# A change to a kernel

A Trainium2 kernel in Tile. Each change is traced through the code before it is run; then its result is given, and at the end why.

## The inputs

From the reference program:

~~~python
kernel_name = 'mk_prb_d2_jaxref_r4_28a8d3'
~~~

The reference program's inputs, by name, type and shape:

~~~text
L0_attn_hidden_states: float32 [4, 512, 512]
L0_attn_position_ids: int32 [4, 512]
L0_attn_q_w: float32 [512, 512]
L0_attn_k_w: float32 [512, 512]
L0_attn_v_w: float32 [512, 512]
L0_attn_o_w: float32 [512, 512]
L0_attn_W1: float32 [32, 16, 16]
L0_attn_b1: float32 [32, 1, 16]
L0_attn_ttt_norm_weight: float32 [32, 16]
L0_attn_ttt_norm_bias: float32 [32, 16]
L0_attn_ttt_lr_weight: float32 [32, 1, 512]
L0_attn_ttt_lr_bias: float32 [32, 1]
L0_attn_learnable_token_idx: float32 [16]
L0_attn_post_norm_weight: float32 [512]
L0_attn_post_norm_bias: float32 [512]
L0_ffn_gate_w: float32 [1408, 512]
L0_ffn_up_w: float32 [1408, 512]
L0_ffn_down_w: float32 [512, 1408]
L0_ffn_gate_s: float32 [1408]
L0_ffn_up_s: float32 [1408]
L0_ffn_down_s: float32 [512]
L1_attn_W_DKV: float32 [512, 128]
L1_attn_b_DKV: float32 [128]
L1_attn_W_UK: float32 [128, 2048]
L1_attn_b_UK: float32 [2048]
L1_attn_W_UV: float32 [128, 2048]
L1_attn_b_UV: float32 [2048]
L1_attn_W_DQ: float32 [512, 384]
L1_attn_b_DQ: float32 [384]
L1_attn_W_UQ: float32 [384, 2048]
L1_attn_b_UQ: float32 [2048]
L1_attn_W_QR: float32 [128, 64]
L1_attn_W_KR: float32 [128, 64]
L1_attn_W_O: float32 [2048, 512]
L1_attn_b_O: float32 [512]
L1_ffn_gate_up_proj: float32 [4, 512, 1024]
L1_ffn_down_proj: float32 [4, 512, 512]
~~~

## The kernel

This version passes the check below.

~~~python
import math
from contextlib import ExitStack
from itertools import chain
import numpy as np
import concourse.bass as bass
import concourse.tile as tile
from concourse import mybir
from concourse.masks import make_identity
from concourse._compat import with_exitstack
F32 = mybir.dt.float32
AF = mybir.ActivationFunctionType
ALU = mybir.AluOpType
AX = mybir.AxisListType
PSUM = bass.MemoryType.PSUM
P = 128
B, L, HS = 4, 512, 512
NT = B * L
NC = HS // P
NH, HD, K = 32, 16, 16
NM = L // K
NG = 16
W2 = NG * HD
CH = 4
CT = CH * K
NCHUNK = NM // CH
CW = B * CT
NS = 8
RW = 2 * 64 + 4
START = 20.0
GAPS, LAST_GAPS = (11.0, 4.0, 8.0), (8.0, 2.0, 3.0)
TTT_EPS = 1e-6
LN_EPS = 1e-5
INTER = 1408
NI = INTER // P
H, D, KVC, QC, RD = 16, 128, 128, 384, 64
HALF = RD // 2
THETA = 10000.0
NHG = 4
HPG = H // NHG
KQ = P - HALF
E, EI = 4, 512
@with_exitstack
def trunk_kernel(ctx: ExitStack, tc: tile.TileContext, a: dict, out: bass.AP):
    nc = tc.nc
    const = ctx.enter_context(tc.tile_pool(name="const", bufs=1))
    def load(pool, name, shape, src=None, eng=None):
        t = pool.tile(shape, F32, tag=name, name=name)
        (eng or nc.sync).dma_start(out=t, in_=a[name] if src is None else src)
        return t
    ident = const.tile([P, P], F32, tag="ident", name="ident")
    make_identity(nc, ident)
    eps_ln = const.tile([P, 1], F32, tag="eps_ln", name="eps_ln")
    nc.vector.memset(eps_ln, LN_EPS)
    dram = ctx.enter_context(tc.tile_pool(name="dram", bufs=1, space=bass.MemoryType.DRAM))
    yd = dram.tile([B, L, HS], F32, tag="yd", name="yd")
    xe_d = dram.tile([2 * NCHUNK, P, NC, E, 32], F32, tag="xe_d", name="xe_d")
    bo = const.tile([P, HS], F32, tag="bo", name="bo")
    eps_ttt = const.tile([P, 1], F32, tag="eps_ttt", name="eps_ttt")
    nc.vector.memset(eps_ttt, TTT_EPS)
    def rows_of(ap, b):
        return ap[b].rearrange("(j e) d -> j e d", e=E)
    with ExitStack() as px:
        one = px.enter_context(tc.tile_pool(name="b_one", bufs=1))
        wk = px.enter_context(tc.tile_pool(name="b_wk", bufs=2))
        ps_pj = px.enter_context(tc.tile_pool(name="b_pspj", bufs=2, space=PSUM))
        ps_ff = px.enter_context(tc.tile_pool(name="b_psff", bufs=2, space=PSUM))
        ps_dn = px.enter_context(tc.tile_pool(name="b_psdn", bufs=1, space=PSUM))
        ps_st = px.enter_context(tc.tile_pool(name="b_psst", bufs=1, space=PSUM))
        quarters = [slice(32 * q, 32 * q + 32) for q in range(4)]
        def mm(out, lhsT, rhs, start=True, stop=True):
            nc.tensor.matmul(out, lhsT=lhsT, rhs=rhs, start=start, stop=stop, skip_group_check=True)
        def psum():
            return ps_pj.tile([P, 512], F32, tag="pj", name="pj")
        xTs, xns = {}, {}
        def load_rows(t, src, ch, u):
            for b2 in range(2):
                nc.sync.dma_start(
                    out=t[b2 * CT : (b2 + 1) * CT, :], in_=src[2 * u + b2, ch * CT : (ch + 1) * CT, :]
                )
        def row_norm(dst, src, nm):
            st = wk.tile([P, 6], F32, tag="ln_st", name=f"ln_st{nm}")
            mv = wk.tile([P, 2], F32, tag="ln_mv", name=f"ln_mv{nm}")
            nc.vector.bn_stats(out=st, in_=src)
            nc.vector.bn_aggr(out=mv, in_=st)
            rs = wk.tile([P, 1], F32, tag="ln_rs", name=f"ln_rs{nm}")
            nc.scalar.activation(rs, mv[:, 1:2], AF.Sqrt, bias=eps_ln, scale=1.0)
            nc.vector.reciprocal(rs, rs)
            nc.vector.tensor_scalar(dst, src, mv[:, 0:1], rs, ALU.subtract, ALU.mult)
        def transposed(src):
            pt = psum().rearrange("p (c t) -> p c t", c=NC)
            for c in range(NC):
                nc.tensor.transpose(pt[:, c, :], src[:, c * P : (c + 1) * P], ident)
            return pt
        def norm_rows(ch):
            for u in range(2):
                xt = wk.tile([P, HS], F32, tag="xt", name=f"xt{ch}_{u}", bufs=4)
                load_rows(xt, a["x"], ch, u)
                row_norm(xt, xt, f"{ch}_{u}")
                xns[ch, u] = xt
        def norm_turn(ch):
            xTs[ch] = wk.tile([P, NC, CW], F32, tag="xT", name=f"xT{ch}", bufs=3)
            for u in range(2):
                nc.scalar.copy(xTs[ch][:, :, u * P : (u + 1) * P], transposed(xns.pop((ch, u))))
                yield 0.6
        norm_rows(0)
        wk_w = load(one, "wk", [P, NC, HS], a["wk"].rearrange("(c p) o -> p c o", p=P))
        wv_w = load(one, "wv", [P, NC, HS], a["wv"].rearrange("(c p) o -> p c o", p=P))
        def by_head(name):
            return a[name].rearrange("(al r) (be bp h d) -> al r be bp h d", al=4, be=4, bp=2, h=2)[:, 0, :, 0]
        row = {nm: wk.tile([P, HS], F32, tag="yf", name=f"row_{nm}", bufs=4)[:1] for nm in ("gamma", "beta", "dsc", "small")}
        rows_small = row["small"][:, : P + K]
        for name in ("gamma", "beta"):
            nc.scalar.dma_start(
                out=row[name].rearrange("o (be al x) -> o be al x", be=NC, al=4),
                in_=by_head(name).rearrange("al be h d -> be al (h d)").unsqueeze(0),
            )
        nc.scalar.dma_start(out=rows_small[:, :P], in_=a["lrb"].rearrange("p o -> o p"))
        nc.scalar.dma_start(out=rows_small[:, P:], in_=a["tok"].unsqueeze(0))
        bones = load(one, "bones", [P, P], eng=nc.scalar)
        m2 = load(one, "m2", [P, 2], eng=nc.scalar)
        gamma_row = wk.tile([P, HS], F32, tag="xr", name="gamma_row")
        gbeta_row = one.tile([P, HS], F32, tag="gbeta_row", name="gbeta_row")
        lrw = load(one, "lrw", [P, NC, P], a["lrw"].rearrange("(c p) m -> p c m", p=P))
        wq_w = load(one, "wq", [P, NC, HS], a["wq"].rearrange("(c p) o -> p c o", p=P))
        one_row = one.tile([1, P], F32, tag="one_row", name="one_row")
        nc.vector.memset(one_row, 1.0)
        def spread_row(dst, src):
            pr = psum()[:, : src.shape[-1]]
            mm(pr, one_row, src)
            nc.vector.tensor_copy(dst, pr)
        spread_row(gamma_row, row["gamma"])
        spread_row(gbeta_row, row["beta"])
        lrb = one.tile([P, P + K], F32, tag="lrb", name="lrb")
        spread_row(lrb, rows_small)
        tok = lrb[:, P:]
        sel8 = one.tile([NS, P], F32, tag="sel8", name="sel8")
        tok8 = one.tile([NS, 2, 4, HD], F32, tag="tok8", name="tok8")
        for h in range(2):
            r = slice(4 * h, 4 * h + 4)
            nc.gpsimd.dma_start(
                out=sel8[r], in_=a["bones"].rearrange("(be h r) p -> h be r p", be=4, h=2)[h, :, 0]
            )
            for j, name in enumerate(("gamma", "b1")):
                nc.gpsimd.dma_start(out=tok8[r, j], in_=by_head(name)[:, :, h].rearrange("al be d -> be al d"))
        w0 = one.tile([P, NC, HD], F32, tag="w0", name="w0")
        for al in range(4):
            for h in range(2):
                src = a["W1"].rearrange("p (be bp h d) -> p be bp h d", be=4, bp=2, h=2)
                p0 = 32 * al + 16 * h
                nc.gpsimd.dma_start(out=w0[p0 : p0 + 16], in_=src[32 * al : 32 * al + 16, :, 0, h, :])
        cmask = load(one, "cmask", [P, 2, K], eng=nc.gpsimd)
        tinv = load(one, "tinv", [P, K], eng=nc.gpsimd)
        by_tok = one.tile([P, 2, 4, HD], F32, tag="by_tok", name="by_tok")
        nc.vector.tensor_mul(gbeta_row, gbeta_row, gamma_row)
        nc.vector.tensor_sub(wv_w, wk_w, wv_w)
        nc.vector.tensor_mul(wv_w, wv_w, gamma_row.unsqueeze(1).to_broadcast([P, NC, HS]))
        lrb_s = one.tile([P, NS, 4], F32, tag="lrb_s", name="lrb_s")
        nc.vector.tensor_copy(lrb_s, lrb[:, :P].rearrange("p (al r) -> p r al", r=32)[:, :NS, :])
        for _ in norm_turn(0):
            pass
        rows_d = [dram.tile([CH, NS, K, B, RW], F32, tag=f"rows{ch}", name=f"rows{ch}") for ch in range(NCHUNK)]
        z_d = [dram.tile([NC * P, B, CT], F32, tag=f"z{ch}", name=f"z{ch}") for ch in range(NCHUNK)]
        k1, q1, rows = {}, {}, {}
        def features(ch, w, got, tag, bufs):
            t = got[ch] = wk.tile([P, NC, CW], F32, tag=tag, name=f"{tag}_{ch}", bufs=bufs)
            for be in range(NC):
                pp = psum()[:, :CW]
                for c in range(NC):
                    mm(pp, w[:, c, be * P : (be + 1) * P], xTs[ch][:, c, :], c == 0, c == NC - 1)
                nc.scalar.copy(t[:, be, :], pp)
                yield 1.72
        def keys(ch):
            return features(ch, wk_w, k1, "k1", 2)
        def queries(ch):
            return features(ch, wq_w, q1, "q1", 3)
        def token_tile(ch, u):
            t = wk.tile([P, NS, RW], F32, tag="rows", name=f"rows_{ch}_{u}")
            view = t.rearrange("p (be h) x -> p be h x", h=2)
            tcols = slice(u * P, (u + 1) * P)
            def split(ap):
                return ap.rearrange("p (be al h d) -> p be al h d", be=NC, al=4, h=2)
            pk = psum()
            for be in range(NC):
                nc.tensor.transpose(pk[:, be * P : (be + 1) * P], k1[ch][:, be, tcols], ident)
            for h in range(2):
                nc.scalar.copy(
                    view[:, :, h, 0:64].rearrange("p be (al d) -> p be al d", d=HD), split(pk)[:, :, :, h, :]
                )
            yield 0.6
            pv = psum()
            for c in range(NC):
                mm(pv, xTs[ch][:, c, tcols], wv_w[:, c, :], c == 0, c == NC - 1)
            for h in range(2):
                nc.vector.tensor_add(
                    view[:, :, h, 64:128].rearrange("p be (al d) -> p be al d", d=HD),
                    split(pv)[:, :, :, h, :],
                    split(gbeta_row)[:, :, :, h, :],
                )
            yield 3.43
            pl = psum()[:, : NS * 4].rearrange("p (s al) -> p s al", s=NS)
            for c in range(NC):
                mm(
                    pl,
                    xTs[ch][:, c, tcols],
                    lrw[:, c, :].rearrange("p (al r) -> p r al", r=32)[:, :NS, :],
                    c == 0,
                    c == NC - 1,
                )
            nc.vector.tensor_add(t[:, :, 128:RW], pl, lrb_s)
            nc.scalar.activation(t[:, :, 128:RW], t[:, :, 128:RW], AF.Sigmoid)
            for b2 in range(2):
                for i in range(CH):
                    p0 = b2 * CT + i * K
                    nc.sync.dma_start(
                        out=rows_d[ch][i, :, :, 2 * u + b2, :].rearrange("s t x -> t s x"), in_=t[p0 : p0 + K]
                    )
            yield 1.0
        def spread(ap):
            return ap.unsqueeze(2).to_broadcast([P, NG, HD])
        def prepare(n):
            ch, i = divmod(n, CH)
            kv = wk.tile([P, B, RW], F32, tag="kv", name=f"kv_{n}", bufs=3)
            nc.sync.dma_start(out=kv, in_=rows_d[ch][i].rearrange("s t b x -> (s t) b x"))
            def at(t, r):
                return t[r].rearrange("p be (b t) -> p b be t", b=B)[:, :, :, i * K : (i + 1) * K]
            sk = wk.tile([P, B, NC, 2, K], F32, tag="sk", name=f"sk_{n}")
            for h in range(2):
                nc.gpsimd.tensor_scalar_mul(sk[:, :, :, h, :], at(k1[ch], slice(0, P)), m2[:, h : h + 1])
            for al, r in enumerate(quarters):
                nc.gpsimd.tensor_copy(
                    wq_bd[r, :, al, HD:].rearrange("p (b be) t -> p b be t", b=B), at(q1[ch], r)
                )
            km = wk.tile([P, B, 4, 2, HD], F32, tag="km", name=f"km_{n}")
            for h in range(2):
                nc.gpsimd.tensor_scalar_mul(
                    km[:, :, :, h, :], kv[:, :, 0:64].rearrange("p b (al d) -> p b al d", d=HD), m2n[:, h : h + 1]
                )
            return dict(
                sk=sk.rearrange("p b be h t -> p (b be) (h t)"), km=km.rearrange("p b al h d -> p (b al) (h d)"), kv=kv
            )
        def weights_out(n):
            flat = wacc.rearrange("p b be d -> p (b be) d")
            for al, r in enumerate(quarters):
                (nc.vector.tensor_copy if al < 2 else nc.scalar.copy)(wq_bd[r, :, al, :HD], flat[r])
            wh = wk.tile([P, NG, 2, HD], F32, tag="wh", name=f"wh_{n}")
            for h in range(2):
                nc.scalar.mul(wh[:, :, h, :], flat, m2[:, h : h + 1])
            return wh.rearrange("p g h d -> p g (h d)")
        def first_product(n, pre):
            pz = ps_st.tile([P, NG, 2 * HD], F32, tag="pz", name=f"pz_{n}")
            mm(pz[:, :, :HD], bones, gsum.rearrange("p b al d -> p (b al) d"), True, False)
            for b in range(B):
                for be, r in enumerate(quarters):
                    mm(
                        pz[r, 4 * b : 4 * b + 4, :],
                        pre["sk"][:, 4 * b + be, :],
                        wq_bd[:, 4 * b + be],
                        False,
                        True,
                    )
            return pz
        def gradient(n, pz, pre):
            z = pz[:, :, :HD]
            s = wk.tile([P, NG], F32, tag="s", name=f"s_{n}")
            nc.vector.tensor_reduce(s, z, AX.X, ALU.add)
            xh = wk.tile([P, NG, HD], F32, tag="xh", name=f"xh_{n}", bufs=1)
            nc.vector.scalar_tensor_tensor(xh, spread(s), -1.0 / HD, z, ALU.mult, ALU.add)
            sq = wk.tile([P, NG, HD], F32, tag="sq", name=f"sq_{n}", bufs=1)
            nc.scalar.activation(sq, xh, AF.Square)
            v = wk.tile([P, NG], F32, tag="v", name=f"v_{n}")
            nc.vector.tensor_reduce(v, sq, AX.X, ALU.add)
            r = wk.tile([P, NG], F32, tag="r", name=f"r_{n}")
            nc.scalar.activation(r, v, AF.Sqrt, bias=eps_ttt, scale=1.0 / HD)
            nc.vector.reciprocal(r, r)
            rl = wk.tile([P, B, 4], F32, tag="rl", name=f"rl_{n}")
            nc.vector.tensor_mul(rl, r.rearrange("p (b al) -> p b al", b=B), pre["kv"][:, :, 128:RW])
            nc.vector.tensor_mul(xh, xh, spread(r))
            pair = wk.tile([P, 2, NG, HD], F32, tag="pair", name=f"pair_{n}", bufs=1)
            def by_batch(ap):
                return ap.rearrange("p (b al) d -> p b (al d)", b=B)
            nc.vector.tensor_mul(
                by_batch(pair[:, 0]),
                by_batch(xh),
                g2.rearrange("p al d -> p (al d)").unsqueeze(1).to_broadcast([P, B, 4 * HD]),
            )
            nc.vector.tensor_add(by_batch(pair[:, 0]), by_batch(pair[:, 0]), pre["kv"][:, :, 64:128])
            nc.vector.tensor_mul(pair[:, 1], pair[:, 0], xh)
            s12 = wk.tile([P, 2, NG], F32, tag="s12", name=f"s12_{n}")
            nc.vector.tensor_reduce(
                s12.rearrange("p k g -> p (k g)"), pair.rearrange("p k g d -> p (k g) d"), AX.X, ALU.add
            )
            u = wk.tile([P, NG, HD], F32, tag="u", name=f"u_{n}", bufs=1)
            nc.vector.scalar_tensor_tensor(u, spread(s12[:, 0, :]), -1.0 / HD, pair[:, 0], ALU.mult, ALU.add)
            nc.vector.tensor_mul(xh, xh, spread(s12[:, 1, :]))
            nc.vector.scalar_tensor_tensor(u, xh, -1.0 / HD, u, ALU.mult, ALU.add)
            g = wk.tile([P, NG, HD], F32, tag="grad", name=f"grad_{n}")
            nc.vector.tensor_mul(g, u, spread(rl.rearrange("p b al -> p (b al)")))
            return g
        def update(n, g, pre):
            for be, r in enumerate(quarters):
                (nc.vector.tensor_copy if be < 2 else nc.scalar.copy)(g_bd[r, :, be, :], g[r])
            for b in range(B):
                for al, r in enumerate(quarters):
                    mm(
                        wacc[r, b].rearrange("p be d -> p (be d)"),
                        pre["km"][:, 4 * b + al, :],
                        g_bd[:, 4 * b + al].rearrange("p be d -> p (be d)"),
                        False,
                        True,
                    )
            flat = gsum.rearrange("p b al d -> p (b al) d")
            nc.vector.scalar_tensor_tensor(flat, g, ntok, flat, ALU.mult, ALU.add)
        zch, zbs = {}, {}
        def queries_out(n, wh):
            po = ps_st.tile([P, NC, 4, K + 1], F32, tag="pso", name=f"pso_{n}")
            for b, r in enumerate(quarters):
                for be in range(NC):
                    mm(po[r, be, :, :K], wh[:, 4 * b + be, :], wq_bd[:, 4 * b + be, :, HD:], be == 0, False)
            return po
        def out_operands(n, g, pz):
            gh = wk.tile([P, NG, 2, HD], F32, tag="gh", name=f"gh_{n}")
            for h in range(2):
                nc.gpsimd.tensor_scalar_mul(gh[:, :, h, :], g, m2[:, h : h + 1])
            for be, r in enumerate(quarters):
                nc.vector.scalar_tensor_tensor(
                    a_bd[r, :, be, :K],
                    pz[r, :, HD:],
                    1.0,
                    mneg[r].unsqueeze(1).to_broadcast([32, NG, K]),
                    ALU.add,
                    ALU.mult,
                )
            return gh
        def emit_out(n, po, gh):
            ch, i = divmod(n, CH)
            for al in range(4):
                for b, r in enumerate(quarters):
                    mm(
                        po[r, :, al, :],
                        gh[:, 4 * b + al].rearrange("p h d -> p (h d)"),
                        a_bd[:, 4 * b + al],
                        False,
                        True,
                    )
            if i == 0:
                zch[ch] = wk.tile([P, NG, CT], F32, tag="zch", name=f"zch_{ch}", bufs=1)
            flat = po.rearrange("p be al t -> p (be al) t")
            nc.vector.tensor_add(zch[ch][:, :, i * K : (i + 1) * K], flat[:, :, :K], spread(bias_o))
            nc.vector.tensor_add(bias_o, bias_o, flat[:, :, K])
            if i == CH - 1:
                dst = z_d[ch].rearrange("(x hd) b t -> hd x b t", hd=32)
                for b, r in enumerate(quarters):
                    nc.sync.dma_start(out=dst[:, :, b, :], in_=zch[ch][r])
                zbs[ch] = wk.tile([P, NC, CW], F32, tag="zb", name=f"zb_{ch}", bufs=1)
                nc.sync.dma_start(out=zbs[ch], in_=z_d[ch].rearrange("(be p) b t -> p be (b t)", p=P))
        gs = load(one, "gs", [P, NI], eng=nc.gpsimd)
        us = load(one, "us", [P, NI], eng=nc.gpsimd)
        dsc = one.tile([P, HS], F32, tag="dsc", name="dsc")
        nc.gpsimd.dma_start(out=row["dsc"], in_=a["dsc"].unsqueeze(0))
        hid, yf = {}, {}
        def gate_up(ch, i):
            if i == 0:
                hid[ch] = wk.tile([P, NI, CW], F32, tag="hid", name=f"hid_{ch}", bufs=1)
            pf = ps_ff.tile([P, 2, CW], F32, tag="pf", name=f"pf_{ch}_{i}")
            for j, nm in enumerate(("wg", "wu")):
                w = wk.tile([P, NC, P], F32, tag=nm, name=f"{nm}_{ch}_{i}")
                nc.sync.dma_start(out=w, in_=a[nm][i])
                for c in range(NC):
                    mm(pf[:, j, :], w[:, c, :], xTs[ch][:, c, :], c == 0, c == NC - 1)
            sg = wk.tile([P, CW], F32, tag="sg", name=f"sg_{ch}_{i}")
            nc.scalar.activation(sg, pf[:, 0, :], AF.Silu, scale=gs[:, i : i + 1])
            nc.vector.scalar_tensor_tensor(
                hid[ch][:, i, :], pf[:, 1, :], us[:, i : i + 1], sg, ALU.mult, ALU.mult
            )
            yield 3.43
        def down(ch, u):
            xr = wk.tile([P, HS], F32, tag="xr", name=f"xr_{ch}_{u}")
            load_rows(xr, a["x"], ch, u)
            pd = ps_dn.tile([P, HS], F32, tag="pd", name=f"pd_{ch}_{u}")
            for i in range(NI):
                w = wk.tile([P, HS], F32, tag="wd", name=f"wd_{ch}_{u}_{i}", bufs=4)
                nc.sync.dma_start(out=w, in_=a["wd"][i * P : (i + 1) * P, :])
                mm(pd, hid[ch][:, i, u * P : (u + 1) * P], w, i == 0, i == NI - 1)
                if i in (3, 7):
                    yield 3.43
            t = wk.tile([P, HS], F32, tag="yf", name=f"yf_{ch}_{u}", bufs=4)
            nc.vector.tensor_mul(t, pd, dsc)
            nc.gpsimd.tensor_add(xr, xr, brow)
            nc.gpsimd.tensor_add(t, t, xr)
            yf[ch, u] = t
            yield 2.57
        ch8 = one.tile([NS, 4, 32], F32, tag="ch8", name="ch8")
        for j, name in enumerate(("gamma", "beta")):
            nc.gpsimd.dma_start(
                out=ch8[4 * j : 4 * j + 4], in_=by_head(name).rearrange("al be h d -> be al (h d)")
            )
        by_ch = one.tile([P, NS], F32, tag="by_ch", name="by_ch")
        gamma_ch, beta_ch = by_ch[:, :NC], by_ch[:, NC:]
        pnw = load(one, "pnw", [P, NC], eng=nc.gpsimd)
        pnb = load(one, "pnb", [P, NC], eng=nc.gpsimd)
        wo = one.tile([P, NC, HS], F32, tag="wo", name="wo")
        ones16 = one.tile([P, P], F32, tag="ones16", name="ones16")
        nc.vector.tensor_scalar_mul(ones16, bones, 1.0 / HD)
        onesd = one.tile([P, P], F32, tag="onesd", name="onesd")
        nc.vector.memset(onesd, 1.0 / HS)
        brow = one.tile([P, HS], F32, tag="brow", name="brow")
        def finish_constants():
            nc.sync.dma_start(out=wo, in_=a["wo"].rearrange("(c p) o -> p c o", p=P))
            spread_row(dsc, row["dsc"])
            pt = psum()[:, :NS]
            nc.tensor.transpose(pt, ch8.rearrange("s al x -> s (al x)"), ident[:NS, :NS])
            nc.vector.tensor_copy(by_ch, pt)
            yield 1.0
            pr = psum()
            for c in range(NC):
                pnb_b = wk.tile([P, P], F32, tag="pnb_b", name=f"pnb_b{c}")
                nc.vector.tensor_copy(pnb_b, pnb[:, c : c + 1].to_broadcast([P, P]))
                mm(pr, pnb_b, wo[:, c, :], c == 0, c == NC - 1)
            nc.vector.tensor_copy(brow, pr)
            for c in range(NC):
                nc.vector.tensor_scalar_mul(wo[:, c, :], wo[:, c, :], pnw[:, c : c + 1])
            yield 3.43
        ones32 = one.tile([P, P], F32, tag="ones32", name="ones32")
        nc.vector.memset(ones32, 1.0 / 32)
        buv16 = one.tile([H, D], F32, tag="buv16", name="buv16")
        nc.gpsimd.dma_start(out=buv16, in_=a["b_UV"].rearrange("(h d) -> h d", d=D))
        buv_b = one.tile([P, H, 32], F32, tag="buv_b", name="buv_b")
        nc.gpsimd.dma_start(out=bo, in_=a["b_O"].unsqueeze(0).to_broadcast([P, HS]))
        def value_bias(hg):
            if hg == 0:
                pt = psum()[:, :H]
                nc.tensor.transpose(pt, buv16, ident[:H, :H])
                nc.vector.tensor_copy(buv_b, pt.unsqueeze(2).to_broadcast([P, H, 32]))
            pb = psum()
            for h, r in enumerate(quarters):
                w = wk.tile([P, HS], F32, tag="wd", name=f"wob_{hg}_{h}", bufs=4)
                nc.sync.dma_start(out=w, in_=a["W_O"][(4 * hg + h) * D : (4 * hg + h + 1) * D, :])
                mm(pb[r], buv_b[:, 4 * hg + h, :], w)
            part = wk.tile([P, HS], F32, tag="xt", name=f"bo_part{hg}", bufs=4)
            nc.vector.tensor_copy(part, pb)
            yield 1.3
            pb = psum()
            mm(pb, ones32, part)
            nc.vector.tensor_add(bo, pb, bo)
            yield 0.86
        def finish(ch):
            zb = zbs.pop(ch)
            sq = wk.tile([P, NC, CW], F32, tag="pn_sq", name=f"pn_sq_{ch}", bufs=1)
            nc.scalar.activation(sq, zb, AF.Square)
            for j in range(2):
                half = zb[:, 2 * j : 2 * j + 2].rearrange("p c t -> p (c t)")
                pv = psum()
                mm(pv, ones16, sq[:, 2 * j : 2 * j + 2].rearrange("p c t -> p (c t)"))
                rs = wk.tile([P, 512], F32, tag="pn_rs", name=f"pn_rs_{ch}_{j}", bufs=1)
                nc.scalar.activation(rs, pv, AF.Sqrt, bias=eps_ttt, scale=1.0)
                nc.vector.reciprocal(rs, rs)
                nc.vector.tensor_mul(half, half, rs)
            for be in range(NC):
                nc.scalar.activation(
                    zb[:, be], zb[:, be], AF.Identity, bias=beta_ch[:, be : be + 1], scale=gamma_ch[:, be : be + 1]
                )
            nc.gpsimd.tensor_add(zb, zb, q1[ch])
            yield 1.72
            pm = psum()[:, :CW]
            for be in range(NC):
                mm(pm, onesd, zb[:, be], be == 0, be == NC - 1)
            nc.vector.tensor_sub(zb, zb, pm.unsqueeze(1).to_broadcast([P, NC, CW]))
            nc.scalar.activation(sq, zb, AF.Square)
            yield 1.72
            pt = psum()
            rt = wk.tile([P, 2], F32, tag="pn_rt", name=f"pn_rt_{ch}")
            for u in range(2):
                for be in range(NC):
                    mm(pt[:, u : u + 1], sq[:, be, u * P : (u + 1) * P], onesd[:, :1], be == 0, be == NC - 1)
            nc.scalar.activation(rt, pt[:, :2], AF.Sqrt, bias=eps_ttt, scale=1.0)
            nc.vector.reciprocal(rt, rt)
            for u in range(2):
                po = psum()
                for be in range(NC):
                    mm(po, zb[:, be, u * P : (u + 1) * P], wo[:, be, :], be == 0, be == NC - 1)
                t = yf.pop((ch, u))
                nc.vector.scalar_tensor_tensor(t, po, rt[:, u : u + 1], t, ALU.mult, ALU.add)
                for b2 in range(2):
                    nc.sync.dma_start(
                        out=yd[2 * u + b2, ch * CT : (ch + 1) * CT, :], in_=t[b2 * CT : (b2 + 1) * CT, :]
                    )
                xt = wk.tile([P, HS], F32, tag="xt", name=f"x1_{ch}_{u}", bufs=4)
                row_norm(xt, t, f"1_{ch}_{u}")
                xns[ch, u] = xt
                yield 4.4
            for u in range(2):
                xs = wk.tile([P, NC, E, 32], F32, tag="xs", name=f"xs_{ch}_{u}")
                nc.scalar.copy(xs, transposed(xns.pop((ch, u))).rearrange("p c (j e) -> p c e j", e=E))
                nc.sync.dma_start(out=xe_d[2 * ch + u], in_=xs)
                yield 0.6
        def between(ch):
            fin = finish(ch - 1) if ch > 0 else iter(())
            for i in range(NI):
                yield from gate_up(ch, i)
                if i == NI - 3:
                    yield from take(fin, 1)
            if ch == 0:
                yield from finish_constants()
            nxt = iter(())
            if ch + 1 < NCHUNK:
                nxt = chain(
                    norm_turn(ch + 1), keys(ch + 1), token_tile(ch + 1, 0), token_tile(ch + 1, 1), queries(ch + 1)
                )
            extra = value_bias(ch - 1) if 1 <= ch <= NHG else iter(())
            for u in range(2):
                dn = down(ch, u)
                for j in range(3):
                    yield from take(nxt, 2)
                    yield from take(dn, 1)
                    yield from take(fin, 1)
            yield from extra
            yield from nxt
            done.add(ch + 1)
            yield from fin
            if ch + 2 < NCHUNK:
                norm_rows(ch + 2)
        def take(it, k):
            for _ in range(k):
                v = next(it, None)
                if v is not None:
                    yield v
        done = {0}
        work = chain(*(between(ch) for ch in range(NCHUNK)))
        due = 0.0
        def fill(us):
            nonlocal due
            due += us
            while due > 0 and (v := next(work, None)) is not None:
                due -= v
        norm_rows(1)
        for _ in chain(keys(0), token_tile(0, 0), token_tile(0, 1), queries(0)):
            pass
        nc.vector.tensor_add(tok, tok, tinv)
        nc.vector.tensor_scalar(tok, tok, 0.0, 1.0 / HD, ALU.max, ALU.mult)
        ntok = one.tile([P, 1], F32, tag="ntok", name="ntok")
        nc.vector.tensor_scalar_mul(ntok, tok[:, K - 1 : K], -1.0)
        m2n = one.tile([P, 2], F32, tag="m2n", name="m2n")
        nc.vector.tensor_scalar_mul(m2n, m2, ntok)
        mneg = one.tile([P, K], F32, tag="mneg", name="mneg")
        nc.vector.tensor_add(mneg, cmask[:, 0, :], cmask[:, 1, :])
        nc.vector.tensor_mul(mneg, mneg, tok)
        pt = psum()[:, :P]
        mm(pt, sel8, tok8.rearrange("s j al d -> s (j al d)"))
        nc.vector.tensor_copy(by_tok.rearrange("p j al d -> p (j al d)"), pt)
        g2, b0 = by_tok[:, 0], by_tok[:, 1]
        nc.vector.tensor_mul(g2, g2, g2)
        def centre(t):
            s = one.tile([P, 4], F32, tag="cen", name="cen")
            nc.vector.tensor_reduce(s, t, AX.X, ALU.add)
            nc.vector.scalar_tensor_tensor(
                t, s.unsqueeze(2).to_broadcast([P, 4, HD]), -1.0 / HD, t, ALU.mult, ALU.add
            )
        centre(w0)
        centre(b0)
        wacc = ps_st.tile([P, B, NC, HD], F32, tag="wacc", name="wacc")
        mm(wacc, ident, w0.unsqueeze(1).to_broadcast([P, B, NC, HD]))
        gsum = one.tile([P, B, 4, HD], F32, tag="gsum", name="gsum")
        nc.vector.tensor_scalar_mul(gsum, b0.unsqueeze(1).to_broadcast([P, B, 4, HD]), 1.0 / HD)
        def zeroed(name, shape):
            t = one.tile(shape, F32, tag=name, name=name)
            nc.gpsimd.memset(t, 0.0)
            return t
        wq_bd = zeroed("wq_bd", [P, NG, 4, 2 * HD])
        g_bd = zeroed("g_bd", [P, NG, 4, HD])
        a_bd = zeroed("a_bd", [P, NG, 4, K + 1])
        for be, r in enumerate(quarters):
            nc.vector.tensor_copy(a_bd[r, :, be, K : K + 1], ntok[r].unsqueeze(1).to_broadcast([32, NG, 1]))
        bias_o = one.tile([P, NG], F32, tag="bias_o", name="bias_o")
        bsel = one.tile([P, 4], F32, tag="bsel", name="bsel")
        nc.vector.tensor_add(
            bsel,
            bones.rearrange("p (be h t) -> p be h t", be=4, h=2)[:, :, 0, 0],
            bones.rearrange("p (be h t) -> p be h t", be=4, h=2)[:, :, 1, 0],
        )
        b0h = one.tile([P, 4, 2, HD], F32, tag="b0h", name="b0h")
        for h in range(2):
            nc.vector.tensor_scalar(b0h[:, :, h, :], b0, m2[:, h : h + 1], 1.0 / HD, ALU.mult, ALU.mult)
        pb = psum()
        for b in range(B):
            for al in range(4):
                mm(
                    pb[quarters[b], :NG].rearrange("p (be al) -> p be al", be=4)[:, :, al],
                    b0h[:, al].rearrange("p h d -> p (h d)"),
                    bsel,
                )
        nc.vector.tensor_copy(bias_o, pb[:, :NG])
        fill(START)
        pre = prepare(0)
        for n in range(NM):
            wh = weights_out(n)
            pz = first_product(n, pre)
            po = queries_out(n, wh)
            g = gradient(n, pz, pre)
            gh = out_operands(n, g, pz)
            gaps = GAPS if n // CH + 1 < NCHUNK else LAST_GAPS
            fill(gaps[0])
            update(n, g, pre)
            fill(gaps[1])
            emit_out(n, po, gh)
            fill(gaps[2])
            if n + 1 < NM:
                while (n + 1) // CH not in done:
                    fill(1.0)
                pre = prepare(n + 1)
        import sys; rest=list(work); print("REST", sum(rest), due, file=sys.stderr)
        for _ in chain(rest, finish(NCHUNK - 1)):
            pass
    ypool = ctx.enter_context(tc.tile_pool(name="ypool", bufs=1, reuse_waits="tile"))
    y = [ypool.tile([P, E, HS], F32, tag=f"y{b}", name=f"y{b}") for b in range(B)]
    lat = ctx.enter_context(tc.tile_pool(name="lat", bufs=1, reuse_waits="tile"))
    ckv = lat.tile([P, B, L], F32, tag="ckv", name="ckv")
    cq = lat.tile([P, QC // P, B, L], F32, tag="cq", name="cq")
    with tc.tile_pool(name="d_one", bufs=1, reuse_waits="tile") as one, tc.tile_pool(
        name="d_wk", bufs=2, reuse_waits="tile"
    ) as wk, tc.tile_pool(name="d_ps", bufs=2, space=PSUM) as psp:
        xe = one.tile([P, 2 * NCHUNK, NC, E, 32], F32, tag="xe", name="xe")
        for k in range(2 * NCHUNK):
            nc.sync.dma_start(out=xe[:, k], in_=xe_d[k])
        wdkv = load(one, "W_DKV", [P, NC, KVC], a["W_DKV"].rearrange("(c p) o -> p c o", p=P), nc.gpsimd)
        wdq = load(one, "W_DQ", [P, NC, QC], a["W_DQ"].rearrange("(c p) o -> p c o", p=P), nc.gpsimd)
        bdkv = load(one, "b_DKV", [P, 1], eng=nc.gpsimd)
        bdq = load(one, "b_DQ", [P, QC // P], eng=nc.gpsimd)
        def weights(e):
            gu = wk.tile([P, NC, 2 * EI], F32, tag="gu", name=f"gu_{e}")
            nc.sync.dma_start(out=gu, in_=a["gu"][e].rearrange("(c p) o -> p c o", p=P))
            dn = wk.tile([P, EI // P, HS], F32, tag="dn", name=f"dn_{e}")
            nc.scalar.dma_start(out=dn, in_=a["dn"][e].rearrange("(c p) o -> p c o", p=P))
            return gu, dn
        def product(e, ps, w, col):
            for c in range(NC):
                nc.tensor.matmul(
                    ps, lhsT=w[:, c, col : col + P], rhs=xe[:, :, c, e, :], start=(c == 0), stop=(c == NC - 1)
                )
        def by_chunk(ap):
            return ap.rearrange("p (k b j) -> p k b j", k=NCHUNK, b=B)
        def by_batch(ap):
            return ap.rearrange("p b (k j) -> p k b j", k=NCHUNK)
        ws = {0: weights(0)}
        for b in range(B):
            nc.sync.dma_start(out=y[b], in_=rows_of(yd, b))
        for e in range(E):
            for m in range(1 + QC // P):
                pl = psp.tile([P, B * P], F32, tag="pl", name=f"lat_{e}_{m}")
                cols = slice(e * P, (e + 1) * P)
                if m == 0:
                    product(e, pl, wdkv, 0)
                    dst, bias = ckv[:, :, cols], bdkv
                else:
                    product(e, pl, wdq, (m - 1) * P)
                    dst, bias = cq[:, m - 1, :, cols], bdq[:, m - 1 : m]
                nc.vector.tensor_scalar_add(by_batch(dst), by_chunk(pl), bias)
        for e in range(E):
            gu, dn = ws.pop(e)
            if e + 1 < E:
                ws[e + 1] = weights(e + 1)
            inter = wk.tile([P, EI // P, B * P], F32, tag="inter", name=f"inter_{e}")
            for i in range(EI // P):
                pg = psp.tile([P, B * P], F32, tag="pg", name=f"epg_{e}_{i}")
                product(e, pg, gu, i * P)
                pu = psp.tile([P, B * P], F32, tag="pu", name=f"epu_{e}_{i}")
                product(e, pu, gu, EI + i * P)
                sg = wk.tile([P, B * P], F32, tag="sg", name=f"esg_{e}_{i}")
                nc.scalar.activation(sg, pg, AF.Silu)
                nc.vector.tensor_mul(
                    by_batch(inter[:, i].rearrange("p (b j) -> p b j", b=B)), by_chunk(pu), by_chunk(sg)
                )
            for b in range(B):
                po = psp.tile([P, HS], F32, tag="po", name=f"epo_{e}_{b}")
                for i in range(EI // P):
                    nc.tensor.matmul(
                        po,
                        lhsT=inter[:, i, b * P : (b + 1) * P],
                        rhs=dn[:, i, :],
                        start=(i == 0),
                        stop=(i == EI // P - 1),
                    )
                nc.vector.tensor_add(y[b][:, e, :], po, y[b][:, e, :])
                nc.gpsimd.tensor_add(y[b][:, e, :], y[b][:, e, :], bo)
    with ExitStack() as px:
        one = px.enter_context(tc.tile_pool(name="e_one", bufs=1))
        wk = px.enter_context(tc.tile_pool(name="e_wk", bufs=2))
        ps_pj = px.enter_context(tc.tile_pool(name="e_pspj", bufs=3, space=PSUM))
        ps_sc = px.enter_context(tc.tile_pool(name="e_pssc", bufs=3, space=PSUM))
        ps_tr = px.enter_context(tc.tile_pool(name="e_pstr", bufs=2, space=PSUM))
        scale = 1.0 / math.sqrt(D)
        trig_k = one.tile([P, L], F32, tag="trig_k", name="trig_k")
        nc.sync.dma_start(out=trig_k[RD:, :], in_=a["trig"])
        trig_q = one.tile([P, L], F32, tag="trig_q", name="trig_q")
        nc.vector.tensor_scalar_mul(trig_q[RD:, :], trig_k[RD:, :], scale)
        wqr = load(one, "W_QR", [P, RD])
        wkr = load(one, "W_KR", [P, RD])
        def head_bias(name, wr):
            bias = load(one, name, [P, H])
            pb = ps_pj.tile([P, L], F32, tag="pj", name=f"pb_{name}")
            nc.tensor.matmul(pb[RD:, :H], lhsT=wr, rhs=bias, start=True, stop=True)
            nc.vector.tensor_copy(bias[RD:, :], pb[RD:, :H])
            return bias
        buk = head_bias("b_UK", wkr)
        buq = head_bias("b_UQ", wqr)
        nc.vector.tensor_scalar_mul(buq[:RD, :], buq[:RD, :], scale)
        lv = one.tile([P, B, E, KVC], F32, tag="lv", name="lv")
        for b in range(B):
            pt = ps_tr.tile([P, E, P], F32, tag="tr", name=f"lv_tr_{b}")
            for e in range(E):
                nc.tensor.transpose(pt[:, e, :], ckv[:, b, e * P : (e + 1) * P], ident)
            nc.scalar.copy(lv[:, b], pt)
        def turned(w, nm):
            pt = ps_tr.tile([P, HPG, P], F32, tag="tr", name=f"ptw_{nm}")
            for h in range(HPG):
                nc.tensor.transpose(pt[:, h, :], w[:, h, :], ident)
            t = wk.tile([P, HPG, P], F32, tag="wt", name=f"wt_{nm}")
            nc.scalar.copy(t, pt)
            return t
        def group_weights(hg):
            c = slice(hg * HPG * D, (hg + 1) * HPG * D)
            def loaded(name, src, bufs=2):
                t = wk.tile([P, HPG, src.shape[-1] // HPG], F32, tag=name, name=f"{name}_{hg}", bufs=bufs)
                nc.sync.dma_start(out=t, in_=src.rearrange("p (h d) -> p h d", h=HPG))
                return t
            def fold(w, wr, nm):
                wt = turned(w, f"{nm}_{hg}")
                pw = ps_pj.tile([P, HPG, RD], F32, tag="pj", name=f"pw_{nm}_{hg}")
                for h in range(HPG):
                    nc.tensor.matmul(pw[:, h, :], lhsT=wt[:, h, :], rhs=wr, start=True, stop=True)
                nc.scalar.copy(w[:, :, RD:], pw)
            uk = loaded("uk", a["W_UK"][:, c])
            uq = [loaded(f"uq{i}", a["W_UQ"][i * P : (i + 1) * P, c]) for i in range(QC // P)]
            uv = loaded("uv", a["W_UV"][:, c], bufs=1)
            ow = wk.tile([P, HPG, HS], F32, tag="ow", name=f"ow_{hg}", bufs=1)
            nc.sync.dma_start(out=ow, in_=a["W_O"][c, :].rearrange("(h p) o -> p h o", p=P))
            fold(uk, wkr, "uk")
            for i in range(QC // P):
                fold(uq[i], wqr, f"uq{i}")
            uvt = turned(uv, f"uv_{hg}")
            vo = wk.tile([P, HPG, HS], F32, tag="vo", name=f"vo_{hg}")
            for h in range(HPG):
                pv = ps_pj.tile([P, HS], F32, tag="pj", name=f"pvo_{hg}_{h}")
                nc.tensor.matmul(pv, lhsT=uvt[:, h, :], rhs=ow[:, h, :], start=True, stop=True)
                nc.scalar.copy(vo[:, h, :], pv)
            return dict(uk=uk, uq=uq, vo=vo)
        def rotate(t, ps, bias, trig, nm):
            mid = RD + HALF
            t1 = wk.tile([P, L], F32, tag="t1", name=f"t1_{nm}")
            nc.vector.scalar_tensor_tensor(
                t1[RD:mid, :], ps[RD:mid, :], bias[RD:mid, :], trig[RD:mid, :], ALU.add, ALU.mult
            )
            t2 = wk.tile([P, L], F32, tag="t2", name=f"t2_{nm}")
            nc.vector.scalar_tensor_tensor(
                t2[RD:mid, :], ps[mid:, :], bias[mid:, :], trig[mid:, :], ALU.add, ALU.mult
            )
            nc.vector.tensor_sub(t[RD:mid, :], t1[RD:mid, :], t2[RD:mid, :])
        def queries_keys(hg, b, h, w):
            nm = f"{hg}_{b}_{h}"
            hh = hg * HPG + h
            kT = wk.tile([P, L], F32, tag="kT", name=f"kT_{nm}")
            pk = ps_pj.tile([P, L], F32, tag="pj", name=f"pk_{nm}")
            nc.tensor.matmul(pk, lhsT=w["uk"][:, h, :], rhs=ckv[:, b, :], start=True, stop=True)
            nc.scalar.activation(kT[:RD, :], pk[:RD, :], AF.Identity, bias=buk[:RD, hh : hh + 1], scale=1.0)
            rotate(kT, pk, buk[:, hh : hh + 1], trig_k, f"k{nm}")
            qT = wk.tile([P, L], F32, tag="qT", name=f"qT_{nm}")
            pq = ps_pj.tile([P, L], F32, tag="pj", name=f"pq_{nm}")
            nq = QC // P
            for i in range(nq):
                nc.tensor.matmul(
                    pq, lhsT=w["uq"][i][:, h, :], rhs=cq[:, i, b, :], start=(i == 0), stop=(i == nq - 1)
                )
            nc.scalar.activation(qT[:RD, :], pq[:RD, :], AF.Identity, bias=buq[:RD, hh : hh + 1], scale=scale)
            rotate(qT, pq, buq[:, hh : hh + 1], trig_q, f"q{nm}")
            return qT, kT
        def softmax(qT, kT, nm):
            pr = wk.tile([P, E, L], F32, tag="pr", name=f"prob_{nm}")
            for i in range(E):
                ps = ps_sc.tile([P, L], F32, tag="sc", name=f"sc_{nm}_{i}")
                nc.tensor.matmul(ps, lhsT=qT[:KQ, i * P : (i + 1) * P], rhs=kT[:KQ, :], start=True, stop=True)
                mx = wk.tile([P, 1], F32, tag="mx", name=f"mx_{nm}_{i}", bufs=4)
                nc.vector.tensor_reduce(mx, ps, AX.X, ALU.max, negate=True)
                sm = wk.tile([P, 1], F32, tag="sm", name=f"sm_{nm}_{i}", bufs=4)
                nc.scalar.activation(pr[:, i, :], ps, AF.Exp, bias=mx, scale=1.0, accum_out=sm)
                nc.vector.reciprocal(sm, sm)
                nc.vector.tensor_scalar_mul(pr[:, i, :], pr[:, i, :], sm)
            return pr
        def context(pr, b, ctxT, h, nm):
            prT = wk.tile([P, E, L], F32, tag="prT", name=f"prT_{nm}")
            for i in range(E):
                pt = ps_tr.tile([P, E, P], F32, tag="tr", name=f"tr_{nm}_{i}")
                for k in range(E):
                    nc.tensor.transpose(pt[:, k, :], pr[:, i, k * P : (k + 1) * P], ident)
                nc.scalar.copy(prT[:, :, i * P : (i + 1) * P], pt)
            pc = ps_pj.tile([P, L], F32, tag="pj", name=f"pc_{nm}")
            for k in range(E):
                nc.tensor.matmul(
                    pc, lhsT=lv[:, b, k, :], rhs=prT[:, k, :], start=(k == 0), stop=(k == E - 1)
                )
            nc.vector.tensor_copy(ctxT[:, h, :], pc)
        def project_out(hg, b, w, ctxT):
            for e in range(E):
                po = ps_pj.tile([P, HS], F32, tag="pj", name=f"po_{hg}_{b}_{e}")
                for h in range(HPG):
                    nc.tensor.matmul(
                        po,
                        lhsT=ctxT[:, h, e * P : (e + 1) * P],
                        rhs=w["vo"][:, h, :],
                        start=(h == 0),
                        stop=(h == HPG - 1),
                    )
                nc.vector.tensor_add(y[b][:, e, :], po, y[b][:, e, :])
            if hg == NHG - 1:
                nc.sync.dma_start(out=rows_of(out, b), in_=y[b])
        units = [(hg, b, h) for hg in range(NHG) for b in range(B) for h in range(HPG)]
        ws, cs, qk, probs = {}, {}, {}, {}
        ws[0] = group_weights(0)
        for i in range(len(units) + 2):
            if i < len(units):
                hg, b, h = units[i]
                if h == 0:
                    if b == 1 and hg + 1 < NHG:
                        ws[hg + 1] = group_weights(hg + 1)
                    cs[hg, b] = wk.tile([P, HPG, L], F32, tag="ctxT", name=f"ctxT_{hg}_{b}")
                qk[i] = queries_keys(hg, b, h, ws[hg])
            if 0 <= i - 1 < len(units):
                probs[i - 1] = softmax(*qk.pop(i - 1), f"{i - 1}")
            if i >= 2:
                hg, b, h = units[i - 2]
                context(probs.pop(i - 2), b, cs[hg, b], h, f"{i - 2}")
                if h == HPG - 1:
                    project_out(hg, b, ws[hg], cs[hg, b])
def _constants():
    p = np.arange(P)
    b2, t = (p // 16) % 2, p % 16
    i = np.arange(K)
    same = b2[:, None] == np.arange(2)[None, :]
    causal = t[:, None] <= i[None, :]
    inv_freq = np.float32(1.0) / np.float32(THETA) ** (np.arange(0, RD, 2, dtype=np.float32) / np.float32(RD))
    pos = np.arange(L).reshape(L // E, E).T.reshape(-1).astype(np.float32)
    ang = inv_freq.astype(np.float32)[:, None] * pos[None, :]
    return {
        "m2": same.astype(np.float32),
        "bones": (p[:, None] // 16 == p[None, :] // 16).astype(np.float32),
        "cmask": -(same[:, :, None] & causal[:, None, :]).astype(np.float32),
        "tinv": np.tile((np.float32(1.0) / (i + 1).astype(np.float32))[None], (P, 1)),
        "trig": np.concatenate([np.cos(ang), np.sin(ang)]).astype(np.float32),
    }
def _layout(inp):
    p = np.arange(P)
    q, r16 = p // 32, p % 16
    hg, bp, h2 = np.meshgrid(np.arange(4), np.arange(2), np.arange(2), indexing="ij")
    head = hg.reshape(-1)[None, :] * 8 + q[:, None] * 2 + h2.reshape(-1)[None, :]
    w1 = inp["L0_attn_W1"][head, r16[:, None]].reshape(P, W2)
    b1 = inp["L0_attn_b1"][head, 0].reshape(P, W2)
    gamma = inp["L0_attn_ttt_norm_weight"][head].reshape(P, W2)
    beta = inp["L0_attn_ttt_norm_bias"][head].reshape(P, W2)
    rep = p % 8
    lr_head = (rep // 2) * 8 + q * 2 + rep % 2
    perm = np.concatenate([np.arange(RD, D), np.arange(RD)])
    cols = (np.arange(H)[:, None] * D + perm[None, :]).reshape(-1)
    def by_part(v):
        return v.reshape(-1, P).T
    def tiles(w):
        return w.reshape(NI, P, NC, P).transpose(0, 3, 2, 1)
    return {
        "x": inp["L0_attn_hidden_states"],
        "wq": inp["L0_attn_q_w"].T,
        "wk": inp["L0_attn_k_w"].T,
        "wv": inp["L0_attn_v_w"].T,
        "wo": inp["L0_attn_o_w"].T,
        "W1": w1,
        "b1": b1,
        "gamma": gamma,
        "beta": beta,
        "lrw": inp["L0_attn_ttt_lr_weight"][lr_head, 0].T,
        "lrb": inp["L0_attn_ttt_lr_bias"][lr_head],
        "tok": inp["L0_attn_learnable_token_idx"],
        "pnw": by_part(inp["L0_attn_post_norm_weight"]),
        "pnb": by_part(inp["L0_attn_post_norm_bias"]),
        "wg": tiles(inp["L0_ffn_gate_w"]),
        "wu": tiles(inp["L0_ffn_up_w"]),
        "wd": inp["L0_ffn_down_w"].T,
        "gs": by_part(inp["L0_ffn_gate_s"]),
        "us": by_part(inp["L0_ffn_up_s"]),
        "dsc": inp["L0_ffn_down_s"],
        "W_DKV": inp["L1_attn_W_DKV"],
        "b_DKV": inp["L1_attn_b_DKV"].reshape(P, 1),
        "W_UK": inp["L1_attn_W_UK"][:, cols],
        "b_UK": by_part(inp["L1_attn_b_UK"][cols]),
        "W_UV": inp["L1_attn_W_UV"],
        "b_UV": inp["L1_attn_b_UV"],
        "W_DQ": inp["L1_attn_W_DQ"],
        "b_DQ": by_part(inp["L1_attn_b_DQ"]),
        "W_UQ": inp["L1_attn_W_UQ"][:, cols],
        "b_UQ": by_part(inp["L1_attn_b_UQ"][cols]),
        "W_QR": inp["L1_attn_W_QR"][perm],
        "W_KR": inp["L1_attn_W_KR"][perm],
        "W_O": inp["L1_attn_W_O"],
        "b_O": inp["L1_attn_b_O"],
        "gu": inp["L1_ffn_gate_up_proj"],
        "dn": inp["L1_ffn_down_proj"],
    }
def kernel(**inputs):
    import concourse.bacc as _bacc
    from concourse.bass_utils import run_bass_kernel_spmd as _run
    nc = _bacc.Bacc("TRN2", target_bir_lowering=False, num_devices=1)
    given = {k: np.asarray(v) for k, v in inputs.items()}
    arrays, args = {}, {}
    for name, v in {**_layout(given), **_constants()}.items():
        v = np.ascontiguousarray(v)
        arrays[f"in_{name}"] = v
        args[name] = nc.dram_tensor(f"in_{name}", v.shape, mybir.dt.from_np(v.dtype), kind="ExternalInput").ap()
    out = nc.dram_tensor("out_0", (B, L, HS), F32, kind="ExternalOutput").ap()
    with tile.TileContext(nc) as tc:
        trunk_kernel(tc, args, out)
    r = _run(nc, [arrays], core_ids=[0])
    return r.results[0]["out_0"]
~~~

## The check

Each version is built for the chip and then run in the instruction-level simulator with its race detector on. The run must end, and the outputs must be finite and agree with the reference within bounds. A version can fail by a data race, a semaphore race, a deadlock, NaN or inf, wrong values, a read of memory that it has not written, or a refusal by the build. The simulator fills memory that was never written with NaN and refuses most reads of bytes that still belong to an earlier tile. Tile gives a tile its slot at its first write; tiles of one tag take their slots in the order in which the code first writes them, while other ready work may be reordered; a deadlock over slots is found when the kernel is built. The race detector takes semaphore waits and drains, with what follows from them, as order. Queue order serves between TensorE's matmuls and transposes, except in the row-tile case below; on another engine it does not order a compute instruction's write after an earlier compute instruction's read, whatever the distance. It also counts as data races, when nothing orders them, two engines on one PSUM bank and 32-partition quadrant, reads included; two matmuls from different row tiles of one tiling mode into one bank and quadrant; and two Pool instructions in which different Q7 cores both read or both write the same 16 partitions, the cores being counted from each operand's start partition. A wait on an engine's compute instruction covers its earlier compute instructions. Most reads of SBUF or PSUM bytes last written under another tensor's name are refused, padding included.

## Change 1, to the kernel above

~~~diff
--- before.py
+++ after.py
@@ -607,8 +607,8 @@
                 while (n + 1) // CH not in done:
                     fill(1.0)
                 pre = prepare(n + 1)
-        import sys; rest=list(work); print("REST", sum(rest), due, file=sys.stderr)
-        for _ in chain(rest, finish(NCHUNK - 1)):
+        fin = finish(NCHUNK - 1)
+        for _ in chain(take(fin, 2), work, fin):
             pass
     ypool = ctx.enter_context(tc.tile_pool(name="ypool", bufs=1, reuse_waits="tile"))
     y = [ypool.tile([P, E, HS], F32, tag=f"y{b}", name=f"y{b}") for b in range(B)]
~~~

### Trace

1. The diff has one hunk, after the `for n in range(NM)` loop. It removes the `REST` print, and replaces "all of `work`, then all of `finish(7)`" by "two segments of `finish(7)`, then `work`, then the rest of `finish(7)`". Affected tags: `zb`, `pn_sq`, `pn_rs` (bufs=1), PSUM tag `pj` (bufs=2), and `yf`. No shape or operand changes.

2. Python side: do the first two segments need anything not yet made? `zbs.pop(ch)` takes the entry set by `emit_out(31)`; `q1[7]` exists because n=28 required `7 in done`. `yf.pop((ch, u))` comes only from the third segment on, after `work` has run `down(7, u)`. No KeyError arises.

3. How much of `work` remains after n=31? Costs per item: `gate_up` 11×3.43=37.73; two `down` 18.86; `finish` 1.72+1.72+4.4+4.4+0.6+0.6=13.44; `nxt` 1.2+6.88+10.06+6.88=25.02; constants 4.43; `value_bias` 2.16 for chunks 1 to 4.
between(0)=86.04, between(1..4)=97.21 each, between(5), between(6)=95.05 each. Cumulative through between(6): 664.98. between(7)=70.03.

4. Fills: 20 + 28×23 = 664 by the end of n=27. Earlier chunk ends have fills ahead of work (112 against 86.04, 204 against 183.25, through 572 against 569.93), so no extra fill occurs. At n=27, 664.98 is consumed with the generator parked before `done.add(7)`; one `fill(1.0)` makes due 0.02 and resumes it. That adds 1, so the last chunk brings the total to 665+52=717, rather than 716.

5. Position inside between(7): 717−664.98=52.02. Offsets: nine gate_ups 30.87; first fin(6) segment 32.59; two gate_ups 39.45; dn 42.88; fin second 44.60; dn 48.03; fin third 52.43. Work stops at 52.43. Before the final fill(3) the target was 49.02, which also lands on 52.43. So `finish(6)` is parked after its third yield, with u=0 projected and u=1 not.

6. What remains of `finish(6)` is therefore `po = psum()` and `mm(po, zb[:, be, u * P : (u + 1) * P], wo[:, be, :], ...)` for u=1: four reads of zb_6, into a new `pj` tile. Then come the row norm and transposes.

7. `zb_7` is written by `nc.sync.dma_start(out=zbs[ch], ...)` in emit_out(31), with `bufs=1`. Its slot is free only after the last access of zb_6, namely the u=1 matmuls of step 6. In the old order, could this already block? Those matmuls came next in code, with their `pj` tile ahead of every `pj` tile of finish(7). They did not depend on zb_7, so they could run while the DMA waited; the suspicion closes for the old order.

8. New order, same question. `take(fin, 2)` traces the finish(7) code first: `Square` of zb_7 into pn_sq_7, two `pv = psum()` written by `mm(pv, ones16, sq...)`, then `pm`. pn_sq_6 had its last read in the `pt` matmuls of finish(6)'s third segment, already traced, so `pn_sq` does not block. `pj` does: the first pv write needs sq, hence zb_7's data.
Tiles of tag `pj` are first written in code order, so finish(6)'s u=1 `po` follows pv, pv, pm. The cycle: zb_7's DMA waits for zb_6's release; that waits for the u=1 matmuls; their `po` waits behind pv of finish(7); pv waits for zb_7.

9. Can the two `pj` buffers break it? Only if `po` could be first written ahead of pv. The order of first writes within the tag forbids that, whatever number of slots is free. Reordering other ready work does not help, since every member of the cycle is blocked.

10. Other places: pn_rs_6 is finished; yf tiles of chunk 7 come from later `work` and do not enter the cycle. Removing `list` and print removes no instruction.

11. Forecast: the slot cycle between `zb` (one buffer) and `pj` follows from fixed constants, with 17.6 units of work left including the u=1 read of zb_6. It does not depend on the schedule, and the build should report it before any simulation.

Verdict before the run: it deadlocks (chance of passing: 5 in 100).

### Result

The version deadlocked.

~~~text
DeadlockException: Deadlock detected!
Tile zb_7_8197 (needed by I-8198, InstDMACopy from kernel.py::355) is waiting for a slot of tag 'zb' of pool 'b_wk' (bufs=1); all of that tag's slots are held by zb_6_7401.
If the tiles on a line above must be live at the same time, raise bufs= for their tag or give some of them another tag.
  line 914, in kernel: with tile.TileContext(nc) as tc:
~~~

## Trying a fix

Step 8 found this fault: zb_7_8197, the destination of the zb load I-8198, waits for the sole zb slot (bufs=1) held by zb_6_7401, whose u=1 reader takes its pj tile behind finish(7)'s. That reader must be traced before take(fin, 2).

~~~diff
--- before.py
+++ after.py
@@ -608,4 +608,6 @@
                     fill(1.0)
                 pre = prepare(n + 1)
+        while (NCHUNK - 2, 1) in yf:
+            next(work)
         fin = finish(NCHUNK - 1)
         for _ in chain(take(fin, 2), work, fin):
~~~

The loop ends once yf.pop((6, 1)) has run, two items later: the last part of down(7, 0) and the u=1 projection. All readers of zb_6 then precede finish(7)'s pj tiles. Two segments of finish(7) still run ahead of down(7, 1) and finish(6)'s transposes, whose pj tiles merely queue later. No tile or space is added, so the main risk is an unseen cycle among later tiles, which looks small. Chance of passing: 93 in 100.

The patched version passed the check.

The pass confirms that tracing the u=1 reads of `zb_6` first removes the cycle; it does not single out the `pj` link, and the patched version was not run on a chip. The patch cures the fault and delays `take(fin, 2)` by two items, which no longer trail it. "must be traced before `take(fin, 2)`" is too strong: a second buffer for `zb` is another place to mend, untested and dependent on SBUF space.

## Why change 1 failed

The deciding rule is the check's: tiles of one tag are first written in code order, and a tile takes its slot at that first write. A free slot of a shared tag therefore does not let a later tile overtake an earlier one that is still waiting for data. In the passing kernel, `rest=list(work)` traced the u=1 call before any part of `finish(7)`, so its `po` came ahead of both `pv` tiles and `pm`.

On a chip. The build stops while the instructions are being ordered, so no program exists and nothing reaches a chip.

The trace in hindsight. The forecast was right. Step 8 decided it, resting on steps 4 to 6. One clause of step 7 is inexact: after the parked point the last part of `down(7, 0)` comes before the u=1 matmuls in code, but it takes no `pj` tile, so the step's conclusion stands. Recounted: 37.73 + 18.86 + 25.02 + 4.43 = 86.04; 86.04 + 4×97.21 + 2×95.05 = 664.98; 20 + 28×23 = 664, one `fill(1.0)`, then 4×13 gives 717; 717 − 664.98 = 52.02; the parked offset is 52.43 and 70.03 − 52.43 = 17.60. The first result settles that `zb_6` still held the slot when `zb_7` needed it. The `pj` link is read from the code and not named by the message; the patched version's pass agrees with it. No second fault showed.

To carry over. When a change moves the first part of a pipelined stage ahead of leftover work, find what the leftover still reads from a one-buffer tag the stage refills, and whether its next tile of a shared tag now comes after tiles that need the refill.
